# A change to a kernel

A Trainium2 kernel in Tile for eight cores. Each change is traced through the code before it is run; then its result is given, and at the end why.

## The inputs

From the reference program:

~~~python
kernel_name = 'mk_xattn_ffn_d1_seqx_r4_301bf4'
~~~

The reference program's inputs, by name, type and shape, before any split over the cores:

~~~text
x: bfloat16 [4, 512, 512]
ctx_1024: bfloat16 [4, 512, 256]
L0_xattn_Wq: bfloat16 [128, 256]
L0_xattn_bq: bfloat16 [128]
L0_xattn_Wk: bfloat16 [128, 256]
L0_xattn_bk: bfloat16 [128]
L0_ffn_gate_w: bfloat16 [512, 1536]
L0_ffn_up_w: bfloat16 [512, 1536]
L0_ffn_down_w: bfloat16 [1536, 512]
L0_ffn_gate_scale: bfloat16 [1536]
L0_ffn_up_scale: bfloat16 [1536]
L0_ffn_down_scale: bfloat16 [512]
~~~

## The kernel

This version passes the check below.

~~~python
from concourse import mybir
from concourse.masks import make_identity
BF = mybir.dt.bfloat16
F32 = mybir.dt.float32
U16 = mybir.dt.uint16
ALU = mybir.AluOpType
ACTF = mybir.ActivationFunctionType
AX = mybir.AxisListType
ET = mybir.EngineType
GROUPS = [list(range(8))]
def input_shard_spec():
    ab = ("core_a", "core_b")
    return {
        "x": (ab, "hbm", None),
        "ctx_1024": (ab, None, None),
        "L0_ffn_gate_w": (ab, "hbm"),
        "L0_ffn_up_w": (ab, "hbm"),
        "L0_ffn_down_w": (ab, "hbm"),
    }
def kernel(tc, ins, outs):
    nc = tc.nc
    out = outs[0]
    x_d, ctx_d = ins["x"], ins["ctx_1024"]
    gw_d, uw_d, dw_d = ins["L0_ffn_gate_w"], ins["L0_ffn_up_w"], ins["L0_ffn_down_w"]
    v, a, g, pe = nc.vector, nc.scalar, nc.gpsimd, nc.tensor
    with tc.sbuf_pool(name="sb", bufs=1) as sb, tc.psum_pool(name="ps", bufs=1) as ps, tc.manual_schedule(
        engines={ET.PE, ET.DVE, ET.Activation, ET.Pool, ET.SP}
    ):
        def S(shape, dt, name):
            return sb.tile(shape, dt, name=name)
        def P(shape, dt, tag, bufs):
            return ps.tile(shape, dt, tag=tag, bufs=bufs, name="ps_" + tag)
        ctx_sb = S([128, 4, 256], BF, "ctx_sb")
        wqk_sb = S([128, 2, 256], BF, "wqk_sb")
        bqk = S([1, 2, 128], BF, "bqk")
        ones = S([1, 1], BF, "ones")
        rows = S([24, 128], BF, "rows")
        x_sb = S([128, 2, 512], BF, "x_sb")
        gw = S([128, 768], BF, "gw")
        uw = S([128, 768], BF, "uw")
        dw = S([128, 3, 256], BF, "dw")
        dsc = S([128, 512], BF, "dsc")
        ident = S([128, 128], BF, "ident")
        mhalf = S([128, 1], F32, "mhalf")
        warm = S([128, 512], BF, "warm")
        order = [(0, 0), (1, 0), (0, 1), (1, 1), (0, 2), (1, 2), (2, 0), (2, 1), (2, 2)]
        mine = [[S([128, 256], BF, f"m{w}{c}") for c in range(3)] for w in range(3)]
        allw = [[S([128, 8, 256], BF, f"aw{w}{c}") for c in range(3)] for w in range(3)]
        oall = [[S([128, 8, 256], BF, f"oa{j}{h}") for h in range(2)] for j in range(2)]
        ob = [[S([128, 256], BF, f"ob{j}{h}") for h in range(2)] for j in range(2)]
        pieces = [(j, h) for j in range(2) for h in range(2)]
        cc_cm = tc.collective(
            replica_groups=GROUPS,
            sems=13,
            shared_outs=[allw[w][c][:] for w, c in order] + [oall[j][h][:] for j, h in pieces],
        )
        cc = cc_cm.__enter__()
        inc = [0]
        def send(i, dst, src):
            inc[0] = cc.remote_dma_broadcast_einops(dst[:], src[:], remote_sem=cc.sems[i], repeat="R p f -> S p R f")
        def send_w(i):
            w, c = order[i]
            send(i, allw[w][c], mine[w][c])
        ctx_v = ctx_d[0].rearrange("(k p) c -> p k c", p=128)
        rowv = lambda name: ins[name].rearrange("(o d) -> o d", o=1)
        nc.sync.dma_start(out=ctx_sb[:, 0:2, :], in_=ctx_v[:, 0:2, :])
        nc.sync.dma_start(out=wqk_sb[:, 1, :], in_=ins["L0_xattn_Wk"][:, :])
        nc.sync.dma_start(out=ctx_sb[:, 2:4, :], in_=ctx_v[:, 2:4, :])
        nc.sync.dma_start(out=wqk_sb[:, 0, :], in_=ins["L0_xattn_Wq"][:, :])
        for j in range(2):
            nc.sync.dma_start(out=x_sb[:, j, :], in_=x_d[0, j * 128:(j + 1) * 128, :])
        nc.sync.dma_start(out=gw[:, 0:256], in_=gw_d[:, 0:256])
        nc.sync.dma_start(out=uw[:, 0:256], in_=uw_d[:, 0:256])
        nc.sync.dma_start(out=gw[:, 256:768], in_=gw_d[:, 256:768])
        nc.sync.dma_start(out=uw[:, 256:768], in_=uw_d[:, 256:768])
        nc.sync.dma_start(out=dw[:], in_=dw_d.rearrange("(k p) c -> p k c", p=128))
        v.memset(warm[:], 0.0)
        v.memset(ones[:], 1.0)
        make_identity(nc, ident[:])
        g.dma_start(out=bqk[:, 1, :], in_=rowv("L0_xattn_bk"))
        g.dma_start(out=bqk[:, 0, :], in_=rowv("L0_xattn_bq"))
        g.memset(mhalf[:], -0.5)
        g.dma_start(out=rows[0:12, :], in_=ins["L0_ffn_gate_scale"].rearrange("(o d) -> o d", d=128))
        g.dma_start(out=rows[12:24, :], in_=ins["L0_ffn_up_scale"].rearrange("(o d) -> o d", d=128))
        g.dma_start(
            out=dsc[:], in_=ins["L0_ffn_down_scale"].rearrange("(o d) -> o d", o=1).broadcast_to([128, 512])
        )
        edum = S([1, 1], F32, "edum")
        a.activation(out=edum[:], in_=warm[0:1, 0:1], func=ACTF.Exp)
        def warmup(n, cols=128, tag="x", bufs=4):
            wps = P([128, 512], F32, tag, bufs)
            for _ in range(n):
                pe.matmul(wps[:, 0:cols], lhsT=warm[:, 0:128], rhs=warm[:, 0:cols], start=True, stop=True)
        warmup(4, 512, "t", 2)
        ex = [S([128, 768], BF, f"ex{w}") for w in range(3)]
        wfull = (gw[:], uw[:], dw[:].rearrange("p k c -> p (k c)"))
        def quant_exp(w, c0, c1):
            cs = slice(c0 * 256, c1 * 256)
            v.tensor_scalar(out=ex[w][:, cs].bitcast(U16), in0=wfull[w][:, cs].bitcast(U16), scalar1=0x7F80, scalar2=None, op0=ALU.bitwise_and)
            v.tensor_scalar(out=ex[w][:, cs], in0=ex[w][:, cs], scalar1=2.0 ** -6, scalar2=24.0, op0=ALU.max, op1=ALU.mult)
        def quant_round(eng, w, c):
            t = sb.tile([128, 256], BF, tag="qt", bufs=3, name="qt")
            e = ex[w][:, c * 256:(c + 1) * 256]
            eng.tensor_tensor(out=t[:], in0=wfull[w][:, c * 256:(c + 1) * 256], in1=e, op=ALU.add)
            eng.tensor_tensor(out=mine[w][c][:], in0=t[:], in1=e, op=ALU.subtract)
        def stats_rstd(mv, name):
            rstd = S([128, 1], F32, name)
            v.tensor_scalar(out=mv[:, 1:2], in0=mv[:, 1:2], scalar1=1e-5, scalar2=None, op0=ALU.add)
            g.tensor_tensor(out=rstd[:], in0=mv[:, 1:2], in1=mhalf[:], op=ALU.pow)
            return rstd
        st1 = S([128, 2, 6], F32, "st1")
        mv1 = [S([128, 2], F32, f"mv1{j}") for j in range(2)]
        rst1 = []
        xn = S([128, 2, 512], BF, "xn")
        def ln1_stats(j):
            v.bn_stats(out=st1[:, j, :], in_=x_sb[:, j, :])
        def ln1_aggr(j):
            v.bn_aggr(out=mv1[j][:], in_=st1[:, j, :])
            rst1.append(stats_rstd(mv1[j], f"rstd1{j}"))
        ctxT = S([128, 2, 512], BF, "ctxT")
        wT = S([128, 2, 2, 128], BF, "wT")
        qkT = S([128, 2, 512], BF, "qkT")
        bqf = S([128, 2], F32, "bqf")
        copy = lambda eng: v.tensor_copy if eng == 0 else a.copy
        def ctx_T(h, eng):
            p = P([128, 2, 256], BF, "t", 2)
            for nk in range(2):
                for ck in range(2):
                    pe.transpose(p[:, ck, nk * 128:(nk + 1) * 128], ctx_sb[:, 2 * h + nk, ck * 128:(ck + 1) * 128], ident[:])
            copy(eng)(out=ctxT[:, :, h * 256:(h + 1) * 256], in_=p[:])
        def w_T(w, eng):
            p = P([128, 2, 128], BF, "a", 2)
            for ck in range(2):
                pe.transpose(p[:, ck, :], wqk_sb[:, w, ck * 128:(ck + 1) * 128], ident[:])
            copy(eng)(out=wT[:, w, :, :], in_=p[:])
        def proj(w, h):
            p = P([128, 256], F32, "x", 4)
            for ck in range(2):
                pe.matmul(p[:], lhsT=wT[:, w, ck, :], rhs=ctxT[:, ck, h * 256:(h + 1) * 256], start=ck == 0, stop=ck == 1)
            return p
        def proj_ev(p, w, h, eng):
            o = qkT[:, w, h * 256:(h + 1) * 256]
            if eng == 0:
                v.tensor_scalar(out=o, in0=p[:], scalar1=bqf[:, w:w + 1], scalar2=None, op0=ALU.add)
            else:
                a.activation(out=o, in_=p[:], func=ACTF.Identity, bias=bqf[:, w:w + 1])
        ctx_T(0, 0)
        w_T(1, 1)
        ctx_T(1, 0)
        w_T(0, 1)
        warmup(2, 256)
        ln1_stats(0)
        ln1_stats(1)
        bps = P([128, 2], F32, "t", 2)
        k0 = proj(1, 0)
        for w in (1, 0):
            pe.matmul(bps[:, w:w + 1], lhsT=bqk[:, w, :], rhs=ones[:], start=True, stop=True)
        v.tensor_copy(out=bqf[:], in_=bps[:])
        k1 = proj(1, 1)
        q0 = proj(0, 0)
        q1 = proj(0, 1)
        proj_ev(k0, 1, 0, 1)
        proj_ev(k1, 1, 1, 0)
        proj_ev(q0, 0, 0, 1)
        proj_ev(q1, 0, 1, 0)
        attnT = S([128, 4, 512], BF, "attnT")
        xnT = S([128, 4, 256], BF, "xnT")
        eng_e = {}
        e_s = {}
        def energy(mt):
            p = P([128, 512], F32, *(("a", 2) if mt < 2 else ("x", 4)))
            pe.matmul(p[:], lhsT=qkT[:, 0, mt * 128:(mt + 1) * 128], rhs=qkT[:, 1, :], start=True, stop=True)
            eng_e[mt] = p
        def rowmax(mt):
            nmax = S([128, 1], F32, f"nmax{mt}")
            v.tensor_reduce(out=nmax[:], in_=eng_e[mt][:], axis=AX.X, op=ALU.max, negate=True)
            e = S([128, 512], BF, f"e{mt}")
            ssum = S([128, 1], F32, f"ssum{mt}")
            a.activation(out=e[:], in_=eng_e[mt][:], func=ACTF.Exp, bias=nmax[:], accum_out=ssum[:])
            e_s[mt] = (e, ssum)
        rs_s = [S([128, 1], F32, f"rs{mt}") for mt in range(4)]
        def recip(mt):
            v.reciprocal(out=rs_s[mt][:], in_=e_s[mt][1][:])
        def norm(mt):
            e, ssum = e_s[mt]
            rs = rs_s[mt]
            en = S([128, 512], BF, f"en{mt}")
            v.tensor_scalar(out=en[:], in0=e[:], scalar1=rs[:], scalar2=None, op0=ALU.mult)
            p = P([128, 4, 128], BF, "t", 2)
            for nk in range(4):
                pe.transpose(p[:, nk, :], en[:, nk * 128:(nk + 1) * 128], ident[:])
            return p
        def evac(mt, p, eng):
            (v.tensor_copy if eng == 0 else a.copy)(out=attnT[:, :, mt * 128:(mt + 1) * 128], in_=p[:])
        x2p = [[None, None], [None, None]]
        def residual(hh):
            for j in range(2):
                x2p[j][hh] = P([128, 256], F32, "x", 4)
                pe.matmul(x2p[j][hh][:], lhsT=ident[:], rhs=x_sb[:, j, hh * 256:(hh + 1) * 256], start=True, stop=False)
        def xm(mt):
            for j in range(2):
                for nk in range(4):
                    pe.matmul(
                        x2p[j][mt // 2][:, (mt % 2) * 128:(mt % 2 + 1) * 128], lhsT=xnT[:, nk, j * 128:(j + 1) * 128],
                        rhs=attnT[:, nk, mt * 128:(mt + 1) * 128], start=False, stop=(mt % 2 == 1 and nk == 3),
                    )
        def ln1_norm(j):
            v.tensor_scalar(out=xn[:, j, :], in0=x_sb[:, j, :], scalar1=mv1[j][:, 0:1], scalar2=rst1[j][:], op0=ALU.subtract, op1=ALU.mult)
        def xn_T(j):
            p = P([128, 4, 128], BF, "a", 2)
            for nk in range(4):
                pe.transpose(p[:, nk, :], xn[:, j, nk * 128:(nk + 1) * 128], ident[:])
            a.copy(out=xnT[:, :, j * 128:(j + 1) * 128], in_=p[:])
        for mt in range(4):
            energy(mt)
        kp = P([128, 256], F32, "x", 4)
        def keep(n):
            for _ in range(n):
                pe.matmul(kp[:], lhsT=warm[:, 0:128], rhs=warm[:, 0:256], start=True, stop=True)
        keep(14)
        ln1_aggr(0)
        ln1_aggr(1)
        quant_exp(0, 0, 1)
        for mt in range(4):
            rowmax(mt)
        quant_round(g, 0, 0)
        send_w(0)
        recip(0)
        ln1_norm(0)
        pt0 = norm(0)
        xn_T(0)
        evac(0, pt0, 1)
        recip(1)
        ln1_norm(1)
        pt1 = norm(1)
        xn_T(1)
        evac(1, pt1, 1)
        recip(2)
        quant_exp(1, 0, 1)
        quant_round(g, 1, 0)
        send_w(1)
        pt2 = norm(2)
        residual(0)
        recip(3)
        quant_exp(0, 1, 3)
        quant_round(g, 0, 1)
        send_w(2)
        pt3 = norm(3)
        evac(2, pt2, 0)
        xm(0)
        sdum = S([128, 1], F32, "sdum")
        a.activation(out=sdum[:], in_=mhalf[:], func=ACTF.Silu)
        evac(3, pt3, 0)
        xm(1)
        residual(1)
        xm(2)
        quant_exp(1, 1, 3)
        quant_round(g, 1, 1)
        st2 = S([128, 2, 2, 6], F32, "st2")
        mv2 = [S([128, 2], F32, f"mv2{j}") for j in range(2)]
        rst2 = [None, None]
        v.bn_stats(out=st2[:, 0, 0, :], in_=x2p[0][0][:])
        xm(3)
        v.bn_stats(out=st2[:, 1, 0, :], in_=x2p[1][0][:])
        sc = S([128, 24], F32, "sc")
        p = P([128, 24], BF, "t", 2)
        pe.transpose(p[:], rows[:], ident[:24, :24])
        v.tensor_copy(out=sc[:], in_=p[:])
        warmup(6, 256, "a", 2)
        xc = S([128, 2, 512], BF, "xc")
        hs = [slice(0, 256), slice(256, 512)]
        dgl = [S([128, 128], BF, f"dgl{j}") for j in range(2)]
        def ln2_stats(j):
            v.bn_stats(out=st2[:, j, 1, :], in_=x2p[j][1][:])
            v.bn_aggr(out=mv2[j][:], in_=st2[:, j, :, :])
            rst2[j] = stats_rstd(mv2[j], f"rstd2{j}")
        def ln2_diag(j):
            v.tensor_scalar(out=dgl[j][:], in0=ident[:], scalar1=rst2[j][:], scalar2=-1.0, op0=ALU.mult, op1=ALU.mult)
        xlT = S([128, 4, 256], BF, "xlT")
        def ln2_T(j):
            for k2 in range(2):
                p = P([128, 2, 128], F32, ("t", "a")[k2], 2)
                for hk in range(2):
                    pe.matmul(p[:, hk, :], lhsT=xc[:, j, (2 * k2 + hk) * 128:(2 * k2 + hk + 1) * 128], rhs=dgl[j][:], start=True, stop=True)
                (v.tensor_copy if k2 == 0 else a.copy)(out=xlT[:, 2 * k2:2 * k2 + 2, j * 128:(j + 1) * 128], in_=p[:])
        ln2_stats(0)
        ln2_stats(1)
        for j, hh in ((0, 0), (0, 1), (1, 1)):
            a.activation(out=xc[:, j, hs[hh]], in_=x2p[j][hh][:], func=ACTF.Identity, bias=mv2[j][:, 0:1], scale=-1.0)
        v.tensor_scalar(out=xc[:, 1, hs[0]], in0=x2p[1][0][:], scalar1=mv2[1][:, 0:1], scalar2=-1.0, op0=ALU.subtract, op1=ALU.mult)
        ln2_diag(0)
        ln2_diag(1)
        ln2_T(0)
        ln2_T(1)
        send_w(3)
        quant_round(g, 0, 2)
        send_w(4)
        quant_round(g, 1, 2)
        send_w(5)
        x2 = S([128, 2, 512], F32, "x2")
        fT = S([128, 12, 256], BF, "fT")
        its = [it for c in range(3) for it in (2 * c, 2 * c + 1, 6 + 2 * c, 7 + 2 * c)]
        waited = set()
        for n, it in enumerate(its):
            half, c, o = it // 6, (it % 6) // 2, (it % 2) * 128
            for w in (0, 1):
                i = order.index((w, c))
                if i not in waited:
                    waited.add(i)
                    cc.wait_inc(cc.sems[i], inc[0], acquire=[allw[w][c][:]])
            pg = P([128, 256], F32, "a", 2)
            pu = P([128, 256], F32, "t", 2)
            for w, pp in ((0, pg), (1, pu)):
                if n:
                    for hk in range(4):
                        pe.matmul(pp[:], lhsT=allw[w][c][:, hk * 2 + half, o:o + 128], rhs=xlT[:, hk, :], start=hk == 0, stop=hk == 3)
            if n == 0:
                for j in range(2):
                    for w, pp in ((0, pg), (1, pu)):
                        ts = slice(j * 128, (j + 1) * 128)
                        for hk in range(4):
                            pe.matmul(pp[:, ts], lhsT=allw[w][c][:, hk * 2 + half, o:o + 128], rhs=xlT[:, hk, ts], start=hk == 0, stop=hk == 3)
            s = sb.tile([128, 256], BF, tag="s", bufs=3, name="s")
            a.activation(out=s[:], in_=pg[:], func=ACTF.Silu, scale=sc[:, it:it + 1])
            v.scalar_tensor_tensor(out=fT[:, it, :], in0=pu[:], scalar=sc[:, 12 + it:13 + it], in1=s[:], op0=ALU.mult, op1=ALU.mult)
            if n == 0:
                quant_exp(2, 0, 3)
            if n in (1, 2, 3):
                quant_round(v, 2, n - 1)
                send_w(5 + n)
            if n in (4, 5):
                for hh in range(2):
                    v.tensor_copy(out=x2[:, n - 4, hh * 256:(hh + 1) * 256], in_=x2p[n - 4][hh][:])
        for c in range(3):
            cc.wait_inc(cc.sems[6 + c], inc[0], acquire=[allw[2][c][:]])
        for q, (j, h) in enumerate(pieces):
            p = P([128, 256], F32, "x", 4)
            for n, ik in enumerate(its):
                gq, c = ik // 3, ik % 3
                pe.matmul(p[:], lhsT=fT[:, ik, j * 128:(j + 1) * 128], rhs=allw[2][c][:, 2 * gq + h, :], start=n == 0, stop=n == 11)
            t = sb.tile([128, 256], F32, tag="ot", bufs=2, name="ot")
            cs = slice(h * 256, (h + 1) * 256)
            v.tensor_tensor(out=t[:], in0=p[:], in1=dsc[:, cs], op=ALU.mult)
            v.tensor_tensor(out=ob[j][h][:], in0=t[:], in1=x2[:, j, cs], op=ALU.add)
            send(9 + q, oall[j][h], ob[j][h])
        od = out.rearrange("b (s j p) (h c) -> j h p (b s) c", s=2, j=2, h=2)
        for q, (j, h) in enumerate(pieces):
            cc.wait_inc(cc.sems[9 + q], inc[0], acquire=[oall[j][h][:]])
        for q, (j, h) in enumerate(pieces):
            nc.sync.dma_start(out=od[j, h], in_=oall[j][h][:])
        cc_cm.__exit__(None, None, None)
~~~

## The check

Each version is built for the chip and then run in the instruction-level simulator with its race detector on. The run must end, and the outputs must be finite and agree with the reference within bounds. A version can fail by a data race, a semaphore race, a deadlock, NaN or inf, wrong values, a read of memory that it has not written, or a refusal by the build. The simulator fills memory that was never written with NaN and refuses most reads of bytes that still belong to an earlier tile. Tile gives a tile its slot at its first write; tiles of one tag take their slots in the order in which the code first writes them, while other ready work may be reordered; a deadlock over slots is found when the kernel is built. The race detector takes semaphore waits and drains, with what follows from them, as order. Queue order serves between TensorE's matmuls and transposes, except in the row-tile case below; on another engine it does not order a compute instruction's write after an earlier compute instruction's read, whatever the distance. It also counts as data races, when nothing orders them, two engines on one PSUM bank and 32-partition quadrant, reads included; two matmuls from different row tiles of one tiling mode into one bank and quadrant; and two Pool instructions in which different Q7 cores both read or both write the same 16 partitions, the cores being counted from each operand's start partition. A wait on an engine's compute instruction covers its earlier compute instructions. Most reads of SBUF or PSUM bytes last written under another tensor's name are refused, padding included.

## Change 1, to the kernel above

~~~diff
--- before.py
+++ after.py
@@ -1,4 +1,10 @@
 from concourse import mybir
+from concourse.libnrt import (
+    TRN2_NUM_CORES_PER_NODE,
+    PhysicalAddress,
+    get_dma_mask_from_physical,
+    logical_to_physical_core_id,
+)
 from concourse.masks import make_identity
 BF = mybir.dt.bfloat16
 F32 = mybir.dt.float32
@@ -8,6 +14,12 @@
 AX = mybir.AxisListType
 ET = mybir.EngineType
 GROUPS = [list(range(8))]
+NODE = TRN2_NUM_CORES_PER_NODE
+PIECES = [(0, 0, 256), (0, 256, 256), (1, 0, 256), (1, 256, 256)]
+def route_to_rank0(arm):
+    rank = arm.logical % 8
+    phys0 = logical_to_physical_core_id(arm.logical - rank, arm.node_id_4, trn_type="TRN2")
+    return rank, PhysicalAddress.from_phys(phys0), get_dma_mask_from_physical(arm.pa.phys, phys0)
 def input_shard_spec():
     ab = ("core_a", "core_b")
     return {
@@ -46,13 +58,12 @@
         order = [(0, 0), (1, 0), (0, 1), (1, 1), (0, 2), (1, 2), (2, 0), (2, 1), (2, 2)]
         mine = [[S([128, 256], BF, f"m{w}{c}") for c in range(3)] for w in range(3)]
         allw = [[S([128, 8, 256], BF, f"aw{w}{c}") for c in range(3)] for w in range(3)]
-        oall = [[S([128, 8, 256], BF, f"oa{j}{h}") for h in range(2)] for j in range(2)]
-        ob = [[S([128, 256], BF, f"ob{j}{h}") for h in range(2)] for j in range(2)]
-        pieces = [(j, h) for j in range(2) for h in range(2)]
+        oall = [S([128, 7, n], BF, f"oa{q}") for q, (_, _, n) in enumerate(PIECES)]
+        ob = [S([128, n], BF, f"ob{q}") for q, (_, _, n) in enumerate(PIECES)]
         cc_cm = tc.collective(
             replica_groups=GROUPS,
-            sems=13,
-            shared_outs=[allw[w][c][:] for w, c in order] + [oall[j][h][:] for j, h in pieces],
+            sems=9 + len(PIECES),
+            shared_outs=[allw[w][c][:] for w, c in order] + [o[:] for o in oall],
         )
         cc = cc_cm.__enter__()
         inc = [0]
@@ -333,19 +344,32 @@
                     v.tensor_copy(out=x2[:, n - 4, hh * 256:(hh + 1) * 256], in_=x2p[n - 4][hh][:])
         for c in range(3):
             cc.wait_inc(cc.sems[6 + c], inc[0], acquire=[allw[2][c][:]])
-        for q, (j, h) in enumerate(pieces):
-            p = P([128, 256], F32, "x", 4)
+        for q, (j, c0, nc_) in enumerate(PIECES):
+            p = P([128, nc_], F32, "x", 4)
             for n, ik in enumerate(its):
                 gq, c = ik // 3, ik % 3
-                pe.matmul(p[:], lhsT=fT[:, ik, j * 128:(j + 1) * 128], rhs=allw[2][c][:, 2 * gq + h, :], start=n == 0, stop=n == 11)
-            t = sb.tile([128, 256], F32, tag="ot", bufs=2, name="ot")
-            cs = slice(h * 256, (h + 1) * 256)
+                h, o = c0 // 256, c0 % 256
+                pe.matmul(p[:], lhsT=fT[:, ik, j * 128:(j + 1) * 128], rhs=allw[2][c][:, 2 * gq + h, o:o + nc_], start=n == 0, stop=n == 11)
+            t = sb.tile([128, nc_], F32, tag="ot", bufs=2, name="ot")
+            cs = slice(c0, c0 + nc_)
             v.tensor_tensor(out=t[:], in0=p[:], in1=dsc[:, cs], op=ALU.mult)
-            v.tensor_tensor(out=ob[j][h][:], in0=t[:], in1=x2[:, j, cs], op=ALU.add)
-            send(9 + q, oall[j][h], ob[j][h])
-        od = out.rearrange("b (s j p) (h c) -> j h p (b s) c", s=2, j=2, h=2)
-        for q, (j, h) in enumerate(pieces):
-            cc.wait_inc(cc.sems[9 + q], inc[0], acquire=[oall[j][h][:]])
-        for q, (j, h) in enumerate(pieces):
-            nc.sync.dma_start(out=od[j, h], in_=oall[j][h][:])
+            v.tensor_tensor(out=ob[q][:], in0=t[:], in1=x2[:, j, cs], op=ALU.add)
+        od = out.rearrange("b (s j p) c -> j p (b s) c", s=2, j=2)
+        for arm in tc.SwitchCoreId([ET.Pool, ET.SP], n=512):
+            rank, to, mask = route_to_rank0(arm)
+            if rank:
+                for q in range(len(PIECES)):
+                    cc.remote_dma(
+                        oall[q][:, rank - 1, :], ob[q][:], remote_sem=cc.sems[9 + q],
+                        pid=to.pnc, routing_id=to.rid, dma_engine_mask=mask,
+                    )
+                continue
+            arrivals = 0
+            for r in range(1, 8):
+                src = logical_to_physical_core_id(arm.logical + r, arm.node_id_4, trn_type="TRN2")
+                arrivals += bin(get_dma_mask_from_physical(src, arm.pa.phys)).count("1")
+            for q, (j, c0, n) in enumerate(PIECES):
+                cc.wait_inc(cc.sems[9 + q], arrivals, acquire=[oall[q][:]])
+                nc.sync.dma_start(out=od[j, :, 0, c0:c0 + n], in_=ob[q][:])
+                nc.sync.dma_start(out=od[j, :, 1:8, c0:c0 + n], in_=oall[q][:])
         cc_cm.__exit__(None, None, None)
~~~

### Trace

1. Hunks, in order.
   - Imports: three address helpers and a core-count constant.
   - Module level: `NODE` (never used again), `PIECES` with four entries, and `route_to_rank0`.
   - Buffers: `oall` goes from four [128, 8, 256] tiles to four [128, 7, 256] tiles. `ob` becomes a flat list of four [128, 256] tiles. `sems=9 + len(PIECES)`, and `shared_outs` is rebuilt.
   - Down projection: `c0`, `nc_`, `h`, `o` replace `h`. The tags "x" and "ot" stay.
   - Tail: four broadcasts, four waits and four output DMAs go. In their place comes a `SwitchCoreId` over Pool and SP, with sends on ranks 1 to 7 and waits plus eight output DMAs on rank 0.

2. Collective set-up. `sems=9 + len(PIECES)` is 13, as before. Indices 0 to 8 serve the weights through `send_w`, and 9 to 12 serve `cc.sems[9 + q]`. `shared_outs` has 9 + 4 entries. `oall` shrinks by 512 bytes per partition per tile and `ob` is unchanged, so no space is added. `PIECES` has n = 256 throughout, so the shapes are [128, 7, 256] and [128, 256].

3. Down projection, by hand. At q=0, (0, 0, 256) gives h=0 and o=0, so `rhs` is `allw[2][c][:, 2 * gq + 0, 0:256]`. At q=1, c0=256 gives h=1, o=0 and the slice 0:256. At q=3, j=1, h=1 and `cs` is 256:512. These are the operands of the old loop.
   - `p` is [128, 256] F32, 1 KiB, in one bank under tag "x". `start` comes at n=0 and `stop` at n=11, so each group opens with its clear.
   - Is a previous holder of an "x" slot still live? `x2p` is read by the `x2` copies at n=4 and n=5, written before this loop, and the order of first writes is unchanged. No cycle arises.
   - The inner name `o` is a number here, while `o` in the list comprehension is local to it. `nc_` does not shadow `nc`. This closes.

4. Who writes `ob`? `v.tensor_tensor(out=ob[q][:], in0=t[:], in1=x2[:, j, cs], op=ALU.add)` fills all 256 columns on all 128 partitions. Each `ob[q]` is its own tile written once, so no later piece overwrites bytes a send still reads. The readers are the remote DMA on ranks 1 to 7 and `nc.sync.dma_start(... in_=ob[q][:])` on rank 0. Both are ordinary tile reads inside the context, and the dependency on VectorE is Tile's to place. PSUM and `t` are read by VectorE only, as before.
   - Both engine roles used in the arms, Pool for remote sends and SP for stores, are among those listed in `[ET.Pool, ET.SP]`. Which engine carries `cc.wait_inc` is not printed.

5. Sender arms. Rank 1 writes `oall[q][:, 0, :]`, rank 4 writes slot 3 and rank 7 writes slot 6. Seven disjoint slots of 512 bytes per partition cover [128, 7, 256] completely. Source and destination are both [128, 256] BF, so there is no cast. The target comes from `arm.logical - rank`: logical 13 gives rank 5 and base 8, the first core of its own group of eight. Senders do not write each other's bytes, and nothing on rank 0 writes `oall` locally. `continue` ends the arm's body before any wait, so a sender never waits on `cc.sems[9..12]`, which nobody raises on it. No hang arises there.

6. Do the counts agree? The sender uses `get_dma_mask_from_physical(arm.pa.phys, phys0)`, source then destination. Rank 0 uses `get_dma_mask_from_physical(src, arm.pa.phys)` with `src` from `arm.logical + r`, r = 1 to 7. Both therefore evaluate the same (source, destination) pair, and the node argument matches on both sides.
   - `arrivals` adds the bits of seven masks. If a mask had two bits for each source, the sum would be 14, one per participating engine.
   - The Trainium skill's DMA page says each participating engine's last descriptor is a strongly ordered +1 landing after that engine's data, and only the full count means everything arrived. The wait asks for the full sum over all seven senders, so early increments from one sender cannot stand in for late ones from another.
   - The same page warns that two DMAs sharing one semaphore can satisfy a partial threshold early. Here there is only one threshold, the total, and each sender raises each semaphore for one transfer only, so that warning does not bite.
   - Whether `remote_dma` raises one per mask bit, rather than a fixed number, is decided inside the builder and is not printed. The receiver's sum has exactly the form of one per selected engine.

7. Receiver ordering. At q=0: `cc.wait_inc(cc.sems[9], arrivals, acquire=[oall[0][:]])`, then a store of `ob[0]`, then a store of `oall[0]`. `acquire` names the entire tile the store reads. At q=3 the same holds on semaphore 12. Semaphores 9 to 12 are separate, so a send for piece 1 cannot satisfy piece 0. Rank 0 sends nothing in this phase, and the senders wait for nothing from it, so no circular wait exists.
   - Could a remote write land before rank 0 is ready? A sender's `ob` depends on weights gathered from all cores, including rank 0's own `send_w`. The destination tiles are registered in `shared_outs` and have no earlier local user. This closes.

8. Output indices. `od` has axes j, p, (b s), c. `od[j, :, 0, c0:c0 + n]` is [128, 256], equal to `ob[q]`. `od[j, :, 1:8, c0:c0 + n]` is [128, 7, 256], equal to `oall[q]`. Rank r sits in slot r−1 and lands at index r, the place the old broadcast gave slot R. The four pieces cover both j and both column halves, so the output is fully written on rank 0, and no two stores overlap. The last dim is a contiguous run of 256 elements.

9. Ranks 1 to 7 no longer write `out`. Does the check read their copies? Previously every core stored the complete tensor. The statement speaks of outputs without naming a core. If every core's copy is compared, seven of them would be unwritten, giving NaN or a read of unwritten memory. The printed lines do not settle it. A complete tensor assembled on the first rank is consistent with one core's copy being the result, but that is not proved.

10. Arms and build. `n=512` covers logical ids beyond the eight simulated, and each arm calls the helper with `arm.node_id_4`. For arm 511, rank 7 and base 504; for arm 504, r=7 reaches 511, still within 512. The helper's accepted range is not printed. Both arm engines are in the manual schedule's set. The differing instruction counts of the arms are for the switch construct to balance at its join.

11. Weighing. The data path, slots, counts and indices agree line by line. The remaining risks are the unwritten `out` on seven ranks and the unseen increment rule of `remote_dma`. The riskiest new access is the read of `oall[q][:]` on rank 0. It is closed by `cc.wait_inc(cc.sems[9 + q], arrivals, acquire=[oall[q][:]])`, whose count is formed from the same masks the senders use. The forecast is a pass, with output coverage on the other ranks as the main doubt.

Verdict before the run: it passes the check (chance of passing: 69 in 100).

### Result

The version passed the check.

## Why change 1 passed

A near version read memory that it had not written, or went out of bounds:

~~~text
concourse.bass_interp.WorkerFailure: Worker process crashed during simulation: 2 (exit code 1), 3 (exit code 1), 4 (exit code 1), 5 (exit code 1), 6 (exit code 1), 7 (exit code 1), 8 (exit code 1)
Worker 2 raised RuntimeError: Attempt to read data for sbuf tensor oa0_133 (id: 37) accessed memory that's uninitialized
(The other workers' errors are in this exception's `raised`, and on stderr.)
~~~

From that version to this one:

~~~diff
--- before.py
+++ after.py
@@ -355,21 +355,21 @@
             v.tensor_tensor(out=t[:], in0=p[:], in1=dsc[:, cs], op=ALU.mult)
             v.tensor_tensor(out=ob[q][:], in0=t[:], in1=x2[:, j, cs], op=ALU.add)
-        for arm in tc.SwitchCoreId([ET.Pool], n=128):
+        od = out.rearrange("b (s j p) c -> j p (b s) c", s=2, j=2)
+        for arm in tc.SwitchCoreId([ET.Pool, ET.SP], n=512):
             rank, to, mask = route_to_rank0(arm)
-            for q in range(len(PIECES)):
-                if rank:
+            if rank:
+                for q in range(len(PIECES)):
                     cc.remote_dma(
                         oall[q][:, rank - 1, :], ob[q][:], remote_sem=cc.sems[9 + q],
                         pid=to.pnc, routing_id=to.rid, dma_engine_mask=mask,
                     )
-                else:
-                    total = 0
-                    for r in range(1, 8):
-                        src = logical_to_physical_core_id(arm.logical + r, arm.node_id_4, trn_type="TRN2")
-                        total += bin(get_dma_mask_from_physical(src, arm.pa.phys)).count("1")
-                    cc.wait_inc(cc.sems[9 + q], total, acquire=[oall[q][:]])
-        od = out.rearrange("b (s j p) c -> j p (b s) c", s=2, j=2)
-        for q, (j, c0, n) in enumerate(PIECES):
-            nc.sync.dma_start(out=od[j, :, 0, c0:c0 + n], in_=ob[q][:])
-            nc.sync.dma_start(out=od[j, :, 1:8, c0:c0 + n], in_=oall[q][:])
+                continue
+            arrivals = 0
+            for r in range(1, 8):
+                src = logical_to_physical_core_id(arm.logical + r, arm.node_id_4, trn_type="TRN2")
+                arrivals += bin(get_dma_mask_from_physical(src, arm.pa.phys)).count("1")
+            for q, (j, c0, n) in enumerate(PIECES):
+                cc.wait_inc(cc.sems[9 + q], arrivals, acquire=[oall[q][:]])
+                nc.sync.dma_start(out=od[j, :, 0, c0:c0 + n], in_=ob[q][:])
+                nc.sync.dma_start(out=od[j, :, 1:8, c0:c0 + n], in_=oall[q][:])
         cc_cm.__exit__(None, None, None)
~~~

The riskiest access is the read of `oall[q][:]`, which only remote writes fill, and only on rank 0. Ranks 1 to 7 push their `ob[q]` to rank 0 and receive nothing, so their own `oall` stays unwritten.

The line that keeps this right is `continue`. It ends the sender's arm, so `nc.sync.dma_start(out=od[j, :, 1:8, c0:c0 + n], in_=oall[q][:])` is issued only in an arm whose rank is 0. There it depends on `cc.wait_inc(cc.sems[9 + q], arrivals, acquire=[oall[q][:]])`. A settled rule of the tools decides the order: the declaration holds this core's later accesses to the acquired buffers, and a dependent inside an arm waits for that arm's count.

In the near version both stores stood after the switch, which listed `[ET.Pool]` only. Every core therefore ran them. The message shows it: workers 2 to 8 crashed, worker 1 is not listed, and worker 2 read `oa0_133`, uninitialized. Seven is also the number of ranks that receive nothing; the message does not map workers to ranks. A count could not help them, since no data is ever sent to their `oall`. Moving the stores into the rank-0 arm removes those reads; `ET.SP` joins the switch because the stores are issued from SP.

On a chip. No chip run of this version is shown, and a pass in the simulator leaves that open.

The trace in hindsight. The forecast was right. Step 5 (`continue` and the seven slots) with step 7 (the acquire before the store) decided it, though step 5 credited `continue` only with skipping waits, while it must also skip the store of `oall`; the trace never says that this read would fail on ranks 1 to 7. Step 6 rested on an unprinted increment rule and step 9 on a guess about which copies are compared; the pass settles in the simulator that the counts are met and that ranks 1 to 7 need not write `out`. Step 10's doubts about the helper's range and the join are settled for the build. One statement of step 5 is false: that a sender never waits on `cc.sems[9..12]`, which nobody raises on it. The join pads the senders' counts up to rank 0's total, and the end of the kernel waits for every announced count; the step's conclusion, no hang, still holds.

To carry over. When a broadcast becomes a gather to one core, check that every read of the gather buffer, the output stores included, sits in the receiving core's arm behind its acquire.
